# A change to a kernel

A Trainium2 kernel in raw Bass. Each change is traced through the code before it is run; then its result is given, and at the end why.

## The inputs

From the reference program:

~~~python
kernel_name = 'mk_gnn_resnorm_d1_gnn_r8_0db782'
_drawn_inputs = setup_inputs
def setup_inputs(seed: int=0):
    np.random.seed(seed)
    _w = jnp.asarray
    def _rec_inputs():
        import jax
        import jax.numpy as jnp
        _gk = jax.random.key(seed)
        x = -0.0001006 + 1 * jax.random.normal(jax.random.fold_in(_gk, 1), (6250, 96), jnp.float32)
        src = jax.random.randint(jax.random.fold_in(_gk, 2), (100000,), 0, 6250, jnp.int32)
        dst = jax.random.randint(jax.random.fold_in(_gk, 3), (100000,), 0, 6250, jnp.int32)
        _o = jnp.argsort(dst, stable=True)
        src = src[_o]
        dst = dst[_o]
        edge_attr_96 = 5.93493e-05 + 1.00006 * jax.random.normal(jax.random.fold_in(_gk, 11), (100000, 96), jnp.float32)
        return (x, src, dst, edge_attr_96)
    x, src, dst, edge_attr_96 = _rec_inputs()
    def _L0_gnn_setup():
        import jax, jax.numpy as jnp
        import numpy as np
        N_NODES = 6250
        N_EDGES = 100000
        IN_DIM = 96
        NUM_HEADS = 8
        HEAD_DIM = IN_DIM // NUM_HEADS
        key = jax.random.key(seed)
        ks = jax.random.split(key, 11)
        s = 1.0 / np.sqrt(IN_DIM)
        return {'x': jax.random.normal(ks[0], (N_NODES, IN_DIM), dtype=jnp.float32), 'edge_index': jax.random.randint(ks[1], (2, N_EDGES), 0, N_NODES, dtype=jnp.int64), 'edge_attr': jax.random.normal(ks[2], (N_EDGES, IN_DIM), dtype=jnp.float32), 'Wq': jax.random.normal(ks[3], (IN_DIM, IN_DIM), dtype=jnp.float32) * s, 'bq': jax.random.normal(ks[4], (IN_DIM,), dtype=jnp.float32) * s, 'Wk': jax.random.normal(ks[5], (IN_DIM, IN_DIM), dtype=jnp.float32) * s, 'bk': jax.random.normal(ks[6], (IN_DIM,), dtype=jnp.float32) * s, 'We': jax.random.normal(ks[7], (IN_DIM, IN_DIM), dtype=jnp.float32) * s, 'be': jax.random.normal(ks[8], (IN_DIM,), dtype=jnp.float32) * s, 'Wv': jax.random.normal(ks[9], (IN_DIM, IN_DIM), dtype=jnp.float32) * s, 'bv': jax.random.normal(ks[10], (IN_DIM,), dtype=jnp.float32) * s}
    _L0_gnn_all = _L0_gnn_setup()
    _L0_gnn_in = {k: v for k, v in _L0_gnn_all.items() if k in ('Wq', 'bq', 'Wk', 'bk', 'We', 'be', 'Wv', 'bv')}
    del _L0_gnn_all
    return {'x': x, 'src': src, 'dst': dst, 'edge_attr_96': edge_attr_96, 'L0_gnn_Wq': _L0_gnn_in['Wq'], 'L0_gnn_bq': _L0_gnn_in['bq'], 'L0_gnn_Wk': _L0_gnn_in['Wk'], 'L0_gnn_bk': _L0_gnn_in['bk'], 'L0_gnn_We': _L0_gnn_in['We'], 'L0_gnn_be': _L0_gnn_in['be'], 'L0_gnn_Wv': _L0_gnn_in['Wv'], 'L0_gnn_bv': _L0_gnn_in['bv']}
def setup_inputs(seed=0):
    import zlib
    import numpy as np
    out = dict(_drawn_inputs(seed))
    spreads = {}
    factors = {}
    for name, (base, spread) in spreads.items():
        noise = np.random.default_rng([zlib.crc32(name.encode()), seed]).standard_normal(out[name].shape)
        drawn = base * np.exp(spread * noise) if base else spread * noise
        out[name] = jnp.asarray(drawn.astype(out[name].dtype))
    for name, factor in factors.items():
        out[name] = (out[name] * factor).astype(out[name].dtype)
    return out
~~~

## The kernel

This version passes the check below. Parts that the changes do not touch are left out, as marked.

~~~python
import concourse.bass as bass
from concourse import mybir
from contextlib import ExitStack
P = 128
N = 6250
E = 100000
D = 96
H = 8
HD = D // H
DA = D + 1
T = 8
GE = T * P
NB = 96
TAIL_TILES = (8, 4, 2)
NG = NB + len(TAIL_TILES)
NW = -(-N // P)
NR = (NW + 1) * P
ML = D + H
EPS_Z = 1e-6
EPS_LN = 1e-5
U = 8
TURNS = NB // U
XG = 4
KV_CHUNKS = (4, 6, 10, 10, 8, 6, 4, 2)
Q_CHUNKS = (10, 10, 10, 10, 5, 5)
OT = NW
QB = 5
QW = 42
QR = 3 * QW
PW = QW
BG = 4
NBLK = NB // BG + 1
BC = 3
BW = BC * P
BT = 2 * BG
NX = NR + 4 * P
BLOCK_STEPS = 11
BLOCK_PLACES = {(0, 1): 0, (0, 2): 1, (0, 3): 2, (0, 4): 3, (0, 5): 4, (1, 0): 5, (1, 1): 6, (2, 0): 7, (2, 1): 8, (2, 2): 9,
                (2, 3): 10, (2, 4): 11}
PK, PT0 = 1, 4
PE_EDGES = (T - PT0) * P
OH, OH_FIRST = 14, 12
XP_CHUNKS = 5
OH_SHARE = 7
def chunked(sizes):
    return [(sum(sizes[:c]), size) for c, size in enumerate(sizes)]
def lap(r, k, ring):
    return (U // ring) * r + k // ring + 1
def gnn_program(nc, xT, ones, xrows, src, src_picked, dst_group, dst_tile, eaT, w_node, w_edge, out):
    f32, bf16, i32 = mybir.dt.float32, mybir.dt.bfloat16, mybir.dt.int32
    ALU, ACT, AX = mybir.AluOpType, mybir.ActivationFunctionType, mybir.AxisListType
    kv_table = nc.dram_tensor("kv_table", (NR, 2 * D), f32, kind="Internal").ap()
    q_table = nc.dram_tensor("q_table", (NR, 3 * D), bf16, kind="Internal").ap()
    rel_table = nc.dram_tensor("rel_table", (NG, GE), bf16, kind="Internal").ap()
    range_table = nc.dram_tensor("range_table", (2, NG, 2), f32, kind="Internal").ap()
    acc_table = nc.dram_tensor("acc_table", (NR, ML), f32, kind="Internal").ap()
    ctx = ExitStack()
    with ctx:
        def sb(name, shape, dt):
            return ctx.enter_context(nc.sbuf_tensor(name, shape, dt))
        def ps(name, shape, dt):
            return ctx.enter_context(nc.psum_tensor(name, shape, dt))
        sems = []
        def sem(name):
            sems.append(ctx.enter_context(nc.semaphore(name)))
            return sems[-1]
        wn = sb("wn", [DA, 3 * D], f32)
        we = sb("we", [DA, D], f32)
        xt = sb("xt", [P, NR], f32)
        kv = sb("kv", [P, U, T, 2 * D], f32)
        kv_stage = kv[:].rearrange("p s t f -> p (s t) f")[:, 0:NR // P]
        q_parts = sb("q_parts", [P, NR // P, 3, D], bf16)
        q_rest = sb("q_rest", [P, 2, QB, D], f32)
        blank = sb("blank", [P, BW], bf16)
        xg = sb("xg", [P, XG, T, D], f32)
# ... lines 76 to 93 left out
        node_id = sb("node_id", [P, 1], f32)
        node_row = sb("node_row", [P, P], f32)
        src_wide = sb("src_wide", [P, PE_EDGES], i32)
        src_short = sb("src_short", [P, PE_EDGES], mybir.dt.int16)
        node_of = sb("node_of", [P, NW], f32)
        onehot = xg[:].rearrange("p k t d -> p (k t d)").bitcast(bf16).rearrange("p (s e) -> p s e", e=PE_EDGES)
        x_nodes = xt[:, 0:NW * D].rearrange("p (t d) -> p t d", d=D)
        onehot_more = xt[:, NW * D:NW * D + (OH - OH_FIRST) * PE_EDGES // 2].bitcast(bf16).rearrange(
            "p (s e) -> p s e", e=PE_EDGES)
        x_edges = xt[0:DA, NR - PE_EDGES:NR]
        idx = sb("idx", [P, U, T], i32)
        ea = sb("ea", [DA, 2, GE], f32)
        rel = sb("rel", [P, 4, GE], bf16)
        qwin = sb("qwin", [P, 2, 2, D], bf16)
        pick = sb("pick", [P, 2, GE], bf16)
        place = sb("place", [P, 2, T, PW], f32)
# ... lines 110 to 125 left out
        psQ = ps("psQ", [P, 2, 512], f32)
        psA = ps("psA", [P, 512], f32)
        ps_pick = ps("ps_pick", [P, 512], f32)
        psI = ps("psI", [P, 512], f32)
        psW = ps("psW", [P, 512], f32)
        ps_ids = psI[:, 0:P]
        ps_wt = psW[:, 0:T * H]
        kv_banks = [psE[:, 0], psE[:, 1], psA[:], ps_pick[:]]
        turn_banks, conv_banks = [psE[:, 1], ps_pick[:], psQ[:, 0], psQ[:, 1]], [psA[:], psW[:, :]]
# ... lines 135 to 137 left out
        ids_made, ids_up, zero_set = sem("ids_made"), sem("ids_up"), sem("zero_set")
# ... lines 139 to 147 left out
        ea_in = [sem(f"ea_in{i}") for i in range(2)]
# ... lines 149 to 156 left out
        e_done, q_done, sum_done = sem("e_done"), sem("q_done"), sem("sum_done")
        pick_done, place_done = sem("pick_done"), sem("place_done")
        qk_done, qke_done, logit_done = sem("qk_done"), sem("qke_done"), sem("logit_done")
        clip_done, msg_done = sem("clip_done"), sem("msg_done")
        exp_done, wt_done = sem("exp_done"), sem("wt_done")
        last_root = sem("last_root")
        log_done, fin_done = sem("log_done"), sem("fin_done")
        x_in, x_hi, x_rest, x_mid, x_parts = sem("x_in"), sem("x_hi"), sem("x_rest"), sem("x_mid"), sem("x_parts")
        src_in, src_cast, oh_made, oh_used = sem("src_in"), sem("src_cast"), sem("oh_made"), sem("oh_used")
        picked_up, pconv_mm, pconv_up = sem("picked_up"), sem("pconv_mm"), sem("pconv_up")
        gathers_begun, stores_begun = sem("gathers_begun"), sem("stores_begun")
        def tiles(at):
            return TAIL_TILES[at - NB] if at >= NB else T
        def onehot_of(t):
            return onehot[:, t % OH] if t % OH < OH_FIRST else onehot_more[:, t % OH - OH_FIRST]
        def onehots(k):
            return range(OH_SHARE * (k - 1), OH_SHARE * k)
        def engine_turns(eng, body):
            for at in range(2 * U):
                body(at // U, at % U, at)
            with eng.Fori(2, TURNS - 1) as r:
                for k in range(U):
                    body(r, k, 2 * U + k)
            for at in range(NB - U, NG + 1):
                body(at // U, at % U, at)
        def edge_pass(first):
            def pooled(at):
                if not first or at < 2 * U or at % U != PK:
                    return tiles(at)
                return PT0 if at < NB else 0
            def load_rel(eng, r, k):
                eng.dma_start(rel[:, k % 4], rel_table[bass.ds(U * r + k, 1), :].broadcast_to([P, GE])
                              ).then_inc(rel_in[k % 4], 16)
            def load_idx(eng, g):
                eng.dma_start(idx[:, g % U], src[g]).then_inc(idx_in[g % U], 16)
            def load_ea(eng, r, k):
                eng.dma_start(ea[0:D, k % 2], eaT[bass.ds(U * r + k, 1)].rearrange("o d e -> (o d) e")
                              ).then_inc(ea_in[k % 2], 16)
            def load_windows(eng, r, k):
                _, bases = nc.values_load_multi_w_load_instructions(
                    qbase_int[0:1, bass.ds(2 * U * r + 2 * k, 2)], engines=[eng.engine], min_val=0, max_val=NR - QW)
                for h in range(2):
                    eng.dma_start(qwin[0:QR, k % 2, h],
                                  q_table[bass.ds(bases[h], QW), :].rearrange("p (s d) -> (p s) d", s=3)
                                  ).then_inc(qwin_in[k % 2], 16)
            with nc.Block() as block:
# ... lines 203 to 232 left out
                    def first_loads():
                        sp.wait_ge(rel_out, 16)
                        for g in range(3):
                            load_rel(sp, 0, g)
                        for g in range(2):
                            load_ea(sp, 0, g)
# ... lines 239 to 251 left out
                    def load_rows(q, half):
                        base = sp.value_load(block_int[0:1, bass.ds(q, 1)], min_val=0, max_val=NR - P)
                        sp.dma_start(xb[:, half].rearrange("p t d -> p (t d)"),
                                     xrows[bass.ds(base, BW), :].rearrange("(p t) d -> p (t d)", p=P)
                                     ).then_inc(xb_in[half], 16)
                    def store_rows(q, half, at):
                        base = sp.value_load(block_int[0:1, bass.ds(q, 1)], min_val=0, max_val=NR - P)
                        if at >= 2 * BG:
                            sp.wait_ge(ob_out, 16 * q)
                            sp.sem_inc(stores_begun, 1)
                        sp.wait_ge(fin_done, BC * q + BC)
                        sp.dma_start(out[bass.ds(base, BW), :].rearrange("(p t) d -> p (t d)", p=P),
                                     ob[:, half].rearrange("p t d -> p (t d)")).then_inc(ob_out, 16)
# ... lines 265 to 336 left out
                def _(pe):
# ... lines 338 to 366 left out
                    def to_edges_q(r, k, at):
                        g = U * r + k
                        pe.wait_ge(qwin_in[k % 2], 32 * lap(r, k, 2))
                        pe.wait_ge(pick_done, g + 1)
                        if at >= 1:
                            pe.wait_ge(qk_done, g)
                        for t in range(tiles(at)):
                            last = nc.tensor.matmul(
                                psQ[:, t % 2, t // 2 * D:(t // 2 + 1) * D],
                                pick[0:QR, k % 2, t * P:(t + 1) * P], qwin[0:QR, k % 2, t // (T // 2)],
                                start=True, stop=True)
                        last.then_inc(q_done, 1)
                    def to_edges_e(r, k, at):
                        g = U * r + k
                        pe.wait_ge(ea_in[k % 2], 16 * lap(r, k, 2))
                        if at >= 1:
                            pe.wait_ge(qke_done, g)
                        for t in range(tiles(at)):
                            last = nc.tensor.matmul(
                                psE[:, t % 2, t // 2 * D:(t // 2 + 1) * D],
                                ea[:, k % 2, t * P:(t + 1) * P], we[:], start=True, stop=True)
                        last.then_inc(e_done, 1)
                    def pick_nodes(r, k):
                        if k == 1:
                            pe.wait_ge(pconv_up, 2 * r - 1)
                        for t in onehots(k):
                            pe.wait_ge(oh_made, NW * r - NW + t + 1)
                            for s in range(3):
                                last = nc.tensor.matmul(ps_pick[0:D, 0:PE_EDGES], q_parts[:, t, s], onehot_of(t),
                                                        start=(t == 0 and s == 0), stop=(t == NW - 1 and s == 2))
                            last.then_inc(oh_used, 1)
                    def convert_picked(r, half):
                        if half == 0:
                            pe.wait_ge(picked_up, r - 1)
                        else:
                            pe.wait_ge(pconv_up, 2 * r - 2)
                        for j in range(2):
                            last = nc.tensor.matmul(ps_pick[:, j * 2 * D:(j + 1) * 2 * D],
                                                    x_edges[:, (2 * half + j) * P:(2 * half + j + 1) * P],
                                                    wn[:, 0:2 * D], start=True, stop=True)
                        last.then_inc(pconv_mm, 1)
                    def turn_block(q, half, chunks):
                        pe.wait_ge(block_up, q + 1)
                        nodes = accT[:, half, 0:chunks * P].rearrange("f (p t) -> f t p", t=chunks)
                        for t in range(chunks):
                            last = nc.tensor.transpose(psA[:, t * ML:(t + 1) * ML], nodes[:, t], identity[0:ML, 0:ML])
                        last.then_inc(block_turned, 1)
                    def block_offsets(q):
                        return nc.values_load_multi_w_load_instructions(
                            offsets_int[0:1, bass.ds((BT + 1) * q, BT + 1)], engines=[mybir.EngineType.PE],
                            min_val=0, max_val=BW - PW)[1]
                    at_offsets = []
                    def products(r, k, at):
# ... lines 420 to 422 left out
                        if first and BG <= at < NG and at % BG == 0:
                            turn_block(U // BG * r + k // BG - 1, 1 - k // BG, BC)
                        converts = first and k == 0 and 2 * U <= at <= NB
                        if converts:
                            convert_picked(r, 0)
                        if at + 1 < NG:
                            to_edges_q(r, k + 1, at + 1)
                        if converts:
                            convert_picked(r, 1)
                        if at + 1 < NG:
                            to_edges_e(r, k + 1, at + 1)
                        if first and k >= 1 and U <= at < NB:
                            pick_nodes(r, k)
                        if at < NG:
                            s = k % 2
                            pe.wait_ge(place_done, g + 1)
# ... lines 439 to 457 left out
                            last.then_inc(sum_done, 1)
                        if first and at == U - 1:
                            pe.wait_ge(x_parts, XP_CHUNKS)
                            pe.sem_inc(oh_used, 1)
                    if first:
                        pe.wait_ge(ids_up, 2)
                        for n in range(2 * XG):
                            pe.wait_ge(xg_in[n // 2], 16 * T)
# ... lines 466 to 471 left out
                        def convert(g):
                            turned_x = xt[0:DA, g * GE:(g + 1) * GE]
                            for b in range(T // 2):
                                n = T // 2 * g + b
                                if n >= 2:
                                    pe.wait_ge(conv_up, n - 1)
                                if b % 2 == 0:
                                    pe.wait_ge(turned_up, 2 * g + b // 2 + 1)
                                for j in range(2):
                                    last = nc.tensor.matmul(conv_banks[n % 2][:, j * 2 * D:(j + 1) * 2 * D],
                                                            turned_x[:, (2 * b + j) * P:(2 * b + j + 1) * P],
                                                            wn[:, 0:2 * D], start=True, stop=True)
                                last.then_inc(conv_mm, 1)
                        for g in range(XG - 1):
                            convert(g)
                        pe.wait_ge(turned_up, 2 * XG)
                    to_edges_e(0, 0, 0)
                    to_edges_q(0, 0, 0)
                    if first:
                        convert(XG - 1)
# ... lines 492 to 500 left out
                def _(act):
# ... lines 502 to 517 left out
                        def leading(n):
                            act.wait_ge(q_mm, n + 1)
                            nc.scalar.activation(
                                q_parts[:, n * QB:(n + 1) * QB, 0],
                                q_banks[n % 4][:, 0:QB * D].rearrange("p (j f) -> p j f", j=QB), ACT.Copy,
                                scale=float(HD) ** -0.5).then_inc(q_hi, 1)
# ... lines 524 to 545 left out
                    def x_chunk(tensor, c):
                        each = -(-NW // XP_CHUNKS)
                        return tensor[:, c * each:min(c * each + each, NW)]
                    def leading_x(c):
                        if c == 0:
                            act.wait_ge(q_out, 16 * len(Q_CHUNKS))
                            act.wait_ge(x_in, 16)
                        nc.scalar.activation(x_chunk(q_parts, c)[:, :, 0], x_chunk(x_nodes, c), ACT.Copy
                                             ).then_inc(x_hi, 1)
                    def middle_x(c):
                        act.wait_ge(x_rest, c + 1)
                        nc.scalar.activation(x_chunk(q_parts, c)[:, :, 1], x_chunk(x_nodes, c), ACT.Copy
                                             ).then_inc(x_mid, 1)
                    def keep_picked(r, half, at):
                        act.wait_ge(pconv_mm, 2 * r - 3 + half)
                        t0 = (PT0 if at < NB else 0) + 2 * half
                        nc.scalar.activation(
                            kv[:, PK, t0:t0 + 2],
                            ps_pick[:, 0:4 * D].rearrange("p (j f) -> p j f", j=2), ACT.Copy).then_inc(pconv_up, 1)
                    def block_rstd(q, count):
                        act.wait_ge(block_steps, BLOCK_STEPS * q + 7)
                        nc.scalar.activation(spread[:, 1, 0:count], spread[:, 0, 0:count], ACT.Ln).then_inc(log_done, 1)
                        act.wait_ge(log_done, q + 1)
                        nc.scalar.activation(spread[:, 2, 0:count], spread[:, 1, 0:count], ACT.Exp, scale=-0.5
                                             ).then_inc(block_root, 1)
                    def weights(r, k, at):
# ... lines 572 to 574 left out
                        if first and 3 <= at < 3 + XP_CHUNKS:
                            middle_x(at - 3)
                        converts = first and k == 0 and 2 * U <= at <= NB
                        if converts:
                            act.wait_ge(oh_used, NW * r - NW + 1)
                            nc.scalar.activation(x_edges[0:D], ps_pick[0:D, 0:PE_EDGES], ACT.Copy).then_inc(picked_up, 1)
                        if first and BG <= at < NG and at % BG == 0:
                            act.wait_ge(sum_done, g)
                            nc.scalar.activation(accT[:, 1 - k // BG], psA[0:ML, 0:BW], ACT.Copy).then_inc(block_up, 1)
                        if converts:
                            keep_picked(r, 0, at)
                            keep_picked(r, 1, at)
                        if at < NG:
                            act.wait_ge(clip_done, g + 1)
                            if at >= 1:
# ... lines 590 to 597 left out
                                                 ACT.Exp).then_inc(wt_done, 1)
                        if first and BG <= at < NG and at % BG == 1:
                            block_rstd(U // BG * r + k // BG - 1, BC)
                        if at + 3 < NG:
                            load_rel(act, r, k + 3)
                        if at + 2 < NG:
                            load_ea(act, r, k + 2)
                            load_windows(act, r, k + 2)
                        if at + U < NG and not (first and at < XG):
                            act.dma_start(idx[:, k], src[bass.ds(g + U, 1)].rearrange("o p t -> (o p) t")
                                          ).then_inc(idx_in[k], 16)
                    act.sem_inc(pconv_up, 1)
                    engine_turns(act, weights)
                    if first:
                        act.wait_ge(sum_done, NG)
                        nc.scalar.activation(accT[:, 0, 0:P], psA[0:ML, 0:P], ACT.Copy).then_inc(block_up, 1)
                        block_rstd(NBLK - 1, 1)
                    else:
# ... lines 616 to 620 left out
                def _(dve):
                    chained = [0]
                    def link(ins):
                        chained[0] += 1
                        ins.then_inc(tables_chain, 1)
                        dve.wait_ge(tables_chain, chained[0])
                    if first:
                        dve.wait_ge(ids_made, 3)
                        nc.vector.tensor_copy(ps_ids, node_row[:]).then_inc(ids_up, 1)
                        nc.vector.tensor_scalar(identity[:], node_row[:], node_id[:], None, ALU.is_equal
                                                ).then_inc(ids_up, 1)
                        nc.vector.memset(blank[:], 0.0).then_inc(zero_set, 1)
                        dve.wait_ge(dst_in, 32)
                        halves = dstg[:].rearrange("g (h e) -> g h e", h=2)
# ... lines 635 to 721 left out
                    def make_pick(r, k, at):
                        g = U * r + k
                        dve.wait_ge(rel_in[k % 4], 16 * lap(r, k, 4))
                        if at >= 2:
                            dve.wait_ge(q_done, g - 1)
                        nc.vector.tensor_scalar(pick[0:QR, k % 2], rel[0:QR, k % 4], query_id[0:QR], None,
                                                ALU.is_equal).then_inc(pick_done, 1)
                    def make_place(r, k, at):
                        g = U * r + k
                        nt = tiles(at)
                        if at >= 2:
                            dve.wait_ge(sum_done, g - 1)
                        nc.vector.tensor_tensor(
                            place[:, k % 2, 0:nt], ps_ids[:, 0:PW].unsqueeze(1).broadcast_to([P, nt, PW]),
                            rel_tile[:, bass.ds(g * T, nt)].unsqueeze(2).broadcast_to([P, nt, PW]),
                            ALU.is_equal).then_inc(place_done, 1)
                    def x_chunk(tensor, c):
                        each = -(-NW // XP_CHUNKS)
                        return tensor[:, c * each:min(c * each + each, NW)]
                    def rest_x(c):
                        dve.wait_ge(x_hi, c + 1)
                        nc.vector.tensor_tensor(x_chunk(x_nodes, c), x_chunk(x_nodes, c), x_chunk(q_parts, c)[:, :, 0],
                                                ALU.subtract).then_inc(x_rest, 1)
                    def last_x(c):
                        dve.wait_ge(x_mid, c + 1)
                        nc.vector.tensor_tensor(x_chunk(q_parts, c)[:, :, 2], x_chunk(x_nodes, c),
                                                x_chunk(q_parts, c)[:, :, 1], ALU.subtract).then_inc(x_parts, 1)
                    def make_onehots(r, k):
                        if k == 1:
                            dve.wait_ge(oh_used, NW * r - NW + 1)
                            dve.wait_ge(src_in, 16 * r)
                            nc.vector.tensor_copy(src_short[:], src_wide[:]).then_inc(src_cast, 1)
                            dve.wait_ge(src_cast, r)
                        for t in onehots(k):
                            if t >= OH:
                                dve.wait_ge(oh_used, NW * r - NW + t - OH + 2)
                            nc.vector.tensor_scalar(onehot_of(t), src_short[:], node_of[:, t:t + 1], None,
                                                    ALU.is_equal).then_inc(oh_made, 1)
                    def block_step(n, q, half, count, rows_in, lap_of_rows):
                        if n == 0:
                            dve.wait_ge(block_turned, q + 1)
                        elif n < BLOCK_STEPS:
                            dve.wait_ge(block_steps, BLOCK_STEPS * q + n)
                        sums = psA[:, 0:count * ML].rearrange("p (t f) -> p t f", t=count)
                        y, held, rz = yb[:, 0:count], slice(0, count), rzb[:, :, 0:count]
                        if n == 0:
                            last = nc.vector.tensor_scalar(rz[:, 0], sums[:, :, D:ML], EPS_Z, None, ALU.add)
                        if n == 1:
                            last = nc.vector.reciprocal(rz[:, 1], rz[:, 0])
                        if n == 2:
                            last = nc.vector.tensor_tensor(
                                y.rearrange("p t (h d) -> p t h d", h=H),
                                sums[:, :, 0:D].rearrange("p t (h d) -> p t h d", h=H),
                                rz[:, 1].unsqueeze(3).broadcast_to([P, count, H, HD]), ALU.mult)
                        if n == 3:
                            dve.wait_ge(rows_in, 16 * lap_of_rows)
                            last = nc.vector.tensor_tensor(y, y, xb[:, half] if count == BC else xlast[:], ALU.add)
                        if n == 4:
                            for t in range(count):
                                last = nc.vector.bn_stats(bn[:, t], yb[:, t])
                        if n == 5:
                            dve.sem_inc(stats_seen, 1)
                            for t in range(count):
                                last = nc.vector.bn_aggr(stat[:, t], bn[:, t])
                        if n == 6:
                            last = nc.vector.tensor_scalar(spread[:, 0, held], stat[:, held, 1], EPS_LN, None, ALU.add)
                        if n == 7:
                            dve.wait_ge(block_root, q + 1)
                            last = nc.vector.tensor_tensor(spread[:, 3, held], spread[:, 2, held], spread[:, 2, held],
                                                           ALU.mult)
                        if n == 8:
                            last = nc.vector.tensor_tensor(spread[:, 3, held], spread[:, 3, held], spread[:, 0, held],
                                                           ALU.mult)
                        if n == 9:
                            last = nc.vector.tensor_scalar(spread[:, 4, held], spread[:, 3, held], -0.5, 1.5,
                                                           ALU.mult, ALU.add)
                        if n == 10:
                            last = nc.vector.tensor_tensor(spread[:, 5, held], spread[:, 2, held], spread[:, 4, held],
                                                           ALU.mult)
                        if n < BLOCK_STEPS:
                            last.then_inc(block_steps, 1)
                        else:
                            dve.wait_ge(block_steps, BLOCK_STEPS * q + BLOCK_STEPS)
                            for t in range(count):
                                nc.vector.tensor_scalar(ob[:, half, t], yb[:, t], stat[:, t, 0:1], spread[:, 5, t:t + 1],
                                                        ALU.subtract, ALU.mult).then_inc(fin_done, 1)
                    def arithmetic(r, k, at):
# ... lines 809 to 812 left out
                        nt = tiles(at)
                        def between(place):
                            step = BLOCK_PLACES.get((at % BG, place))
                            if not first or at < BG or step is None:
                                return
                            if step == BLOCK_STEPS and at >= 3 * BG:
                                dve.wait_ge(ob_out, 16 * (U // BG) * r + 16 * (k // BG) - 32)
                            block_step(step, U // BG * r + k // BG - 1, 1 - k // BG, BC, xb_in[1 - k // BG], r + k // BG)
                        if first and U <= at < NB and k >= 1:
                            make_onehots(r, k)
                        dve.wait_ge(q_done, g + 1)
                        if at >= 1:
                            dve.wait_ge(qke_done, g)
                        if first and at < XG:
                            dve.wait_ge(conv_up, T // 2 * (k + 1))
                        else:
                            fills = r if first and k < XG else r + 1
                            if first and k == PK and at >= 2 * U:
                                if at < NB:
                                    dve.wait_ge(kv_in[k], 16 * (PT0 * r + T - PT0))
                                dve.wait_ge(pconv_up, 2 * r - 1)
                            else:
                                dve.wait_ge(kv_in[k], 16 * (T * fills - (T - nt)))
                        by_bank = dict(b=2, t=nt // 2)
                        nc.vector.tensor_tensor(
# ... lines 838 to 889 left out
        def next_pass():
            nc.all_engine_barrier(sems_to_clear=range(sems[0].num, sems[-1].num + 1))
# ... lines 892 to 902 left out
                def _(sp):
                    sp.dma_start(hsum, acc_table[0:NW * P, :].rearrange("(p t) f -> p t f", p=P)).then_inc(w_in, 16)
                    sp.dma_start(xr, xrows[0:NW * P, :].rearrange("(p t) f -> p t f", p=P)).then_inc(we_in, 16)
                    sp.wait_ge(fin_done, 1)
                    sp.dma_start(out[0:NW * P, :].rearrange("(p t) f -> p t f", p=P), y).then_inc(kv_out, 16)
                    sp.wait_ge(kv_out, 16)
                @block.scalar
                def _(act):
                    act.wait_ge(log_done, 1)
                    nc.scalar.activation(y2, y, ACT.Square).then_inc(last_root, 1)
                    act.wait_ge(log_done, 2)
                    nc.scalar.activation(st[:, 3], st[:, 2], ACT.Sqrt).then_inc(last_root, 1)
# ... lines 915 to 917 left out
                    def link(ins):
                        chained[0] += 1
                        ins.then_inc(tables_chain, 1)
                        dve.wait_ge(tables_chain, chained[0])
# ... lines 922 to 950 left out
def kernel(x, src, dst, edge_attr_96, L0_gnn_Wq, L0_gnn_bq, L0_gnn_Wk, L0_gnn_bk, L0_gnn_We, L0_gnn_be,
# ... lines 952 to 989 left out
    args = [nc.dram_tensor(n, a.shape, mybir.dt.from_np(a.dtype), kind="ExternalInput").ap()
            for n, a in arrays.items()]
    out = nc.dram_tensor("out", (NX, D), mybir.dt.float32, kind="ExternalOutput").ap()
# ... lines 993 to 996 left out
~~~

## The check

Each version is built for the chip and then run in the instruction-level simulator with its race detector on. The run must end, and the outputs must be finite and agree with the reference within bounds. A version can fail by a data race, a semaphore race, a deadlock, NaN or inf, wrong values, a read of memory that it has not written, or a refusal by the build. The simulator fills memory that was never written with NaN and refuses most reads of bytes that still belong to an earlier tile. The race detector takes semaphore waits and drains, with what follows from them, as order. Queue order serves between TensorE's matmuls and transposes, except in the row-tile case below; on another engine it does not order a compute instruction's write after an earlier compute instruction's read, whatever the distance. It also counts as data races, when nothing orders them, two engines on one PSUM bank and 32-partition quadrant, reads included; two matmuls from different row tiles of one tiling mode into one bank and quadrant; and two Pool instructions in which different Q7 cores both read or both write the same 16 partitions, the cores being counted from each operand's start partition. A wait on an engine's compute instruction covers its earlier compute instructions. Most reads of SBUF or PSUM bytes last written under another tensor's name are refused, padding included.

## Change 1, to the kernel above

~~~diff
--- before.py
+++ after.py
@@ -37,11 +37,13 @@
 BLOCK_STEPS = 11
 BLOCK_PLACES = {(0, 1): 0, (0, 2): 1, (0, 3): 2, (0, 4): 3, (0, 5): 4, (1, 0): 5, (1, 1): 6, (2, 0): 7, (2, 1): 8, (2, 2): 9,
                 (2, 3): 10, (2, 4): 11}
-PK, PT0 = 1, 4
-PE_EDGES = (T - PT0) * P
-OH, OH_FIRST = 14, 12
+PK, PT0 = 1, 3
+PT = T - PT0
+PE_EDGES = PT * P
+PICK_CHUNKS = (12, 13, 12, 12)
+SEGS = len(PICK_CHUNKS) * PT
+OH_FIRST, OH_NEXT = 9, 12
 XP_CHUNKS = 5
-OH_SHARE = 7
 def chunked(sizes):
     return [(sum(sizes[:c]), size) for c, size in enumerate(sizes)]
 def lap(r, k, ring):
@@ -96,10 +98,14 @@
         src_wide = sb("src_wide", [P, PE_EDGES], i32)
         src_short = sb("src_short", [P, PE_EDGES], mybir.dt.int16)
         node_of = sb("node_of", [P, NW], f32)
-        onehot = xg[:].rearrange("p k t d -> p (k t d)").bitcast(bf16).rearrange("p (s e) -> p s e", e=PE_EDGES)
+        onehot = xg[:].rearrange("p k t d -> p (k t d)")[:, 0:OH_FIRST * PE_EDGES // 2].bitcast(bf16).rearrange(
+            "p (s e) -> p s e", e=PE_EDGES)
         x_nodes = xt[:, 0:NW * D].rearrange("p (t d) -> p t d", d=D)
-        onehot_more = xt[:, NW * D:NW * D + (OH - OH_FIRST) * PE_EDGES // 2].bitcast(bf16).rearrange(
+        onehot_next = xt[:, NW * D:NW * D + (OH_NEXT - OH_FIRST) * PE_EDGES // 2].bitcast(bf16).rearrange(
             "p (s e) -> p s e", e=PE_EDGES)
+        onehot_last = xt[:, 0:max(PICK_CHUNKS) * PE_EDGES // 2].bitcast(bf16).rearrange("p (s e) -> p s e", e=PE_EDGES)
+        parts = sb("parts", [P, len(PICK_CHUNKS), PT, 3, D], bf16)
+        identity_short = sb("identity_short", [P, P], bf16)
         x_edges = xt[0:DA, NR - PE_EDGES:NR]
         idx = sb("idx", [P, U, T], i32)
         ea = sb("ea", [DA, 2, GE], f32)
@@ -126,9 +132,8 @@
         psQ = ps("psQ", [P, 2, 512], f32)
         psA = ps("psA", [P, 512], f32)
         ps_pick = ps("ps_pick", [P, 512], f32)
-        psI = ps("psI", [P, 512], f32)
+        ps_turn = ps("ps_turn", [P, 512], f32)
         psW = ps("psW", [P, 512], f32)
-        ps_ids = psI[:, 0:P]
         ps_wt = psW[:, 0:T * H]
         kv_banks = [psE[:, 0], psE[:, 1], psA[:], ps_pick[:]]
         turn_banks, conv_banks = [psE[:, 1], ps_pick[:], psQ[:, 0], psQ[:, 1]], [psA[:], psW[:, :]]
@@ -162,15 +167,21 @@
         last_root = sem("last_root")
         log_done, fin_done = sem("log_done"), sem("fin_done")
         x_in, x_hi, x_rest, x_mid, x_parts = sem("x_in"), sem("x_hi"), sem("x_rest"), sem("x_mid"), sem("x_parts")
-        src_in, src_cast, oh_made, oh_used = sem("src_in"), sem("src_cast"), sem("oh_made"), sem("oh_used")
+        src_in, src_cast, oh_made = sem("src_in"), sem("src_cast"), sem("oh_made")
+        picked, parts_up, picks_turned = sem("picked"), sem("parts_up"), sem("picks_turned")
         picked_up, pconv_mm, pconv_up = sem("picked_up"), sem("pconv_mm"), sem("pconv_up")
         gathers_begun, stores_begun = sem("gathers_begun"), sem("stores_begun")
         def tiles(at):
             return TAIL_TILES[at - NB] if at >= NB else T
-        def onehot_of(t):
-            return onehot[:, t % OH] if t % OH < OH_FIRST else onehot_more[:, t % OH - OH_FIRST]
-        def onehots(k):
-            return range(OH_SHARE * (k - 1), OH_SHARE * k)
+        def chunk_tiles(c):
+            return range(sum(PICK_CHUNKS[:c]), sum(PICK_CHUNKS[:c + 1]))
+        def onehot_of(c, n):
+            if c % 2:
+                return onehot_last[:, n]
+            return onehot[:, n] if n < OH_FIRST else onehot_next[:, n - OH_FIRST]
+        def segments(k):
+            at = 5 * (k // 2) + 3 * (k % 2)
+            return [(s // PT, s % PT) for s in range(at, at + 3 - k % 2)]
         def engine_turns(eng, body):
             for at in range(2 * U):
                 body(at // U, at % U, at)
@@ -376,33 +387,54 @@
                                 pick[0:QR, k % 2, t * P:(t + 1) * P], qwin[0:QR, k % 2, t // (T // 2)],
                                 start=True, stop=True)
                         last.then_inc(q_done, 1)
-                    def to_edges_e(r, k, at):
+                    def to_edges_e(r, k, at, half):
                         g = U * r + k
-                        pe.wait_ge(ea_in[k % 2], 16 * lap(r, k, 2))
-                        if at >= 1:
-                            pe.wait_ge(qke_done, g)
-                        for t in range(tiles(at)):
+                        nt = tiles(at)
+                        if half == 0:
+                            pe.wait_ge(ea_in[k % 2], 16 * lap(r, k, 2))
+                            if at >= 1:
+                                pe.wait_ge(qke_done, g)
+                        for t in range(nt // 2 * half, nt // 2 * (half + 1)):
                             last = nc.tensor.matmul(
                                 psE[:, t % 2, t // 2 * D:(t // 2 + 1) * D],
                                 ea[:, k % 2, t * P:(t + 1) * P], we[:], start=True, stop=True)
-                        last.then_inc(e_done, 1)
-                    def pick_nodes(r, k):
-                        if k == 1:
-                            pe.wait_ge(pconv_up, 2 * r - 1)
-                        for t in onehots(k):
-                            pe.wait_ge(oh_made, NW * r - NW + t + 1)
-                            for s in range(3):
-                                last = nc.tensor.matmul(ps_pick[0:D, 0:PE_EDGES], q_parts[:, t, s], onehot_of(t),
-                                                        start=(t == 0 and s == 0), stop=(t == NW - 1 and s == 2))
-                            last.then_inc(oh_used, 1)
-                    def convert_picked(r, half):
-                        if half == 0:
-                            pe.wait_ge(picked_up, r - 1)
+                        if half == 1:
+                            last.then_inc(e_done, 1)
+                    def pick_segment(r, c, j, at):
+                        if c > 0 or j > 0:
+                            pe.wait_ge(parts_up, SEGS * r - SEGS + PT * c + j)
+                        elif at >= 2 * U:
+                            pe.wait_ge(pconv_up, 3 * r - 4)
+                        for n, t in enumerate(chunk_tiles(c)):
+                            if j == 0:
+                                pe.wait_ge(oh_made, NW * r - NW + t + 1)
+                            last = nc.tensor.matmul(ps_pick[:, 0:3 * D], onehot_of(c, n)[:, j * P:(j + 1) * P],
+                                                    q_parts[:, t].rearrange("p s d -> p (s d)"),
+                                                    start=(n == 0), stop=(n == PICK_CHUNKS[c] - 1))
+                        last.then_inc(picked, 1)
+                    def turn_picks(r, at):
+                        if at >= 2 * U:
+                            pe.wait_ge(pconv_up, 3 * r - 3)
+                        for j in range(PT):
+                            if j == 0:
+                                pe.wait_ge(parts_up, SEGS * r - 1)
+                            if j == PT - 1:
+                                pe.wait_ge(parts_up, SEGS * r)
+                            bank, at_col = (ps_turn, j * P) if j < 4 else (ps_pick, 0)
+                            for n in range(3 * len(PICK_CHUNKS)):
+                                last = nc.tensor.matmul(bank[0:D, at_col:at_col + P], parts[:, n // 3, j, n % 3],
+                                                        identity_short[:], start=(n == 0),
+                                                        stop=(n == 3 * len(PICK_CHUNKS) - 1))
+                            if j == 3 or j == PT - 1:
+                                last.then_inc(picks_turned, 1)
+                    def convert_picked(r, part):
+                        if part < 2:
+                            pe.wait_ge(picked_up, 2 * r - 3 + part)
                         else:
-                            pe.wait_ge(pconv_up, 2 * r - 2)
-                        for j in range(2):
-                            last = nc.tensor.matmul(ps_pick[:, j * 2 * D:(j + 1) * 2 * D],
-                                                    x_edges[:, (2 * half + j) * P:(2 * half + j + 1) * P],
+                            pe.wait_ge(pconv_up, 3 * r - 5)
+                        bank = ps_pick if part == 1 else ps_turn
+                        for n, j in enumerate(range(2 * part, min(2 * part + 2, PT))):
+                            last = nc.tensor.matmul(bank[:, n * 2 * D:(n + 1) * 2 * D], x_edges[:, j * P:(j + 1) * P],
                                                     wn[:, 0:2 * D], start=True, stop=True)
                         last.then_inc(pconv_mm, 1)
                     def turn_block(q, half, chunks):
@@ -423,16 +455,26 @@
                         if first and BG <= at < NG and at % BG == 0:
                             turn_block(U // BG * r + k // BG - 1, 1 - k // BG, BC)
                         converts = first and k == 0 and 2 * U <= at <= NB
+                        picks = first and U <= at < NB
                         if converts:
                             convert_picked(r, 0)
+                            convert_picked(r, 1)
                         if at + 1 < NG:
                             to_edges_q(r, k + 1, at + 1)
-                        if converts:
-                            convert_picked(r, 1)
+                        if picks:
+                            pick_segment(r, *segments(k)[0], at)
                         if at + 1 < NG:
-                            to_edges_e(r, k + 1, at + 1)
-                        if first and k >= 1 and U <= at < NB:
-                            pick_nodes(r, k)
+                            to_edges_e(r, k + 1, at + 1, 0)
+                        if picks:
+                            pick_segment(r, *segments(k)[1], at)
+                        if converts and at < NB:
+                            convert_picked(r, 2)
+                        if at + 1 < NG:
+                            to_edges_e(r, k + 1, at + 1, 1)
+                        if picks and k % 2 == 0:
+                            pick_segment(r, *segments(k)[2], at)
+                        if picks and k == U - 1:
+                            turn_picks(r, at)
                         if at < NG:
                             s = k % 2
                             pe.wait_ge(place_done, g + 1)
@@ -458,7 +500,6 @@
                             last.then_inc(sum_done, 1)
                         if first and at == U - 1:
                             pe.wait_ge(x_parts, XP_CHUNKS)
-                            pe.sem_inc(oh_used, 1)
                     if first:
                         pe.wait_ge(ids_up, 2)
                         for n in range(2 * XG):
@@ -485,7 +526,8 @@
                         for g in range(XG - 1):
                             convert(g)
                         pe.wait_ge(turned_up, 2 * XG)
-                    to_edges_e(0, 0, 0)
+                    to_edges_e(0, 0, 0, 0)
+                    to_edges_e(0, 0, 0, 1)
                     to_edges_q(0, 0, 0)
                     if first:
                         convert(XG - 1)
@@ -556,12 +598,25 @@
                         act.wait_ge(x_rest, c + 1)
                         nc.scalar.activation(x_chunk(q_parts, c)[:, :, 1], x_chunk(x_nodes, c), ACT.Copy
                                              ).then_inc(x_mid, 1)
-                    def keep_picked(r, half, at):
-                        act.wait_ge(pconv_mm, 2 * r - 3 + half)
-                        t0 = (PT0 if at < NB else 0) + 2 * half
+                    def keep_parts(r, c, j):
+                        act.wait_ge(picked, SEGS * r - SEGS + PT * c + j + 1)
+                        nc.scalar.activation(parts[:, c, j], ps_pick[:, 0:3 * D].rearrange("p (s d) -> p s d", s=3),
+                                             ACT.Copy).then_inc(parts_up, 1)
+                    def keep_turned(r):
+                        act.wait_ge(picks_turned, 2 * r - 1)
+                        nc.scalar.activation(x_edges[0:D, 0:4 * P], ps_turn[0:D, :], ACT.Copy).then_inc(picked_up, 1)
+                        act.wait_ge(picks_turned, 2 * r)
+                        nc.scalar.activation(x_edges[0:D, 4 * P:PT * P], ps_pick[0:D, 0:P], ACT.Copy
+                                             ).then_inc(picked_up, 1)
+                    def keep_picked(r, part, at):
+                        act.wait_ge(pconv_mm, 3 * r - 5 + part)
+                        t0 = (PT0 if at < NB else 0) + 2 * part
+                        count = min(2, PT - 2 * part)
+                        bank = ps_pick if part == 1 else ps_turn
                         nc.scalar.activation(
-                            kv[:, PK, t0:t0 + 2],
-                            ps_pick[:, 0:4 * D].rearrange("p (j f) -> p j f", j=2), ACT.Copy).then_inc(pconv_up, 1)
+                            kv[:, PK, t0:t0 + count],
+                            bank[:, 0:count * 2 * D].rearrange("p (j f) -> p j f", j=count), ACT.Copy
+                            ).then_inc(pconv_up, 1)
                     def block_rstd(q, count):
                         act.wait_ge(block_steps, BLOCK_STEPS * q + 7)
                         nc.scalar.activation(spread[:, 1, 0:count], spread[:, 0, 0:count], ACT.Ln).then_inc(log_done, 1)
@@ -575,15 +630,13 @@
                         if first and 3 <= at < 3 + XP_CHUNKS:
                             middle_x(at - 3)
                         converts = first and k == 0 and 2 * U <= at <= NB
+                        picks = first and U <= at < NB
                         if converts:
-                            act.wait_ge(oh_used, NW * r - NW + 1)
-                            nc.scalar.activation(x_edges[0:D], ps_pick[0:D, 0:PE_EDGES], ACT.Copy).then_inc(picked_up, 1)
+                            keep_picked(r, 0, at)
+                            keep_picked(r, 1, at)
                         if first and BG <= at < NG and at % BG == 0:
                             act.wait_ge(sum_done, g)
                             nc.scalar.activation(accT[:, 1 - k // BG], psA[0:ML, 0:BW], ACT.Copy).then_inc(block_up, 1)
-                        if converts:
-                            keep_picked(r, 0, at)
-                            keep_picked(r, 1, at)
                         if at < NG:
                             act.wait_ge(clip_done, g + 1)
                             if at >= 1:
@@ -598,15 +651,25 @@
                                                  ACT.Exp).then_inc(wt_done, 1)
                         if first and BG <= at < NG and at % BG == 1:
                             block_rstd(U // BG * r + k // BG - 1, BC)
+                        if picks:
+                            keep_parts(r, *segments(k)[0])
                         if at + 3 < NG:
                             load_rel(act, r, k + 3)
                         if at + 2 < NG:
                             load_ea(act, r, k + 2)
+                        if picks:
+                            keep_parts(r, *segments(k)[1])
+                        if converts and at < NB:
+                            keep_picked(r, 2, at)
+                        if at + 2 < NG:
                             load_windows(act, r, k + 2)
                         if at + U < NG and not (first and at < XG):
                             act.dma_start(idx[:, k], src[bass.ds(g + U, 1)].rearrange("o p t -> (o p) t")
                                           ).then_inc(idx_in[k], 16)
-                    act.sem_inc(pconv_up, 1)
+                        if picks and k % 2 == 0:
+                            keep_parts(r, *segments(k)[2])
+                        if picks and k == U - 1:
+                            keep_turned(r)
                     engine_turns(act, weights)
                     if first:
                         act.wait_ge(sum_done, NG)
@@ -626,8 +689,9 @@
                         dve.wait_ge(tables_chain, chained[0])
                     if first:
                         dve.wait_ge(ids_made, 3)
-                        nc.vector.tensor_copy(ps_ids, node_row[:]).then_inc(ids_up, 1)
                         nc.vector.tensor_scalar(identity[:], node_row[:], node_id[:], None, ALU.is_equal
+                                                ).then_inc(ids_up, 1)
+                        nc.vector.tensor_scalar(identity_short[:], node_row[:], node_id[:], None, ALU.is_equal
                                                 ).then_inc(ids_up, 1)
                         nc.vector.memset(blank[:], 0.0).then_inc(zero_set, 1)
                         dve.wait_ge(dst_in, 32)
@@ -732,7 +796,7 @@
                         if at >= 2:
                             dve.wait_ge(sum_done, g - 1)
                         nc.vector.tensor_tensor(
-                            place[:, k % 2, 0:nt], ps_ids[:, 0:PW].unsqueeze(1).broadcast_to([P, nt, PW]),
+                            place[:, k % 2, 0:nt], node_row[:, 0:PW].unsqueeze(1).broadcast_to([P, nt, PW]),
                             rel_tile[:, bass.ds(g * T, nt)].unsqueeze(2).broadcast_to([P, nt, PW]),
                             ALU.is_equal).then_inc(place_done, 1)
                     def x_chunk(tensor, c):
@@ -746,17 +810,20 @@
                         dve.wait_ge(x_mid, c + 1)
                         nc.vector.tensor_tensor(x_chunk(q_parts, c)[:, :, 2], x_chunk(x_nodes, c),
                                                 x_chunk(q_parts, c)[:, :, 1], ALU.subtract).then_inc(x_parts, 1)
-                    def make_onehots(r, k):
-                        if k == 1:
-                            dve.wait_ge(oh_used, NW * r - NW + 1)
-                            dve.wait_ge(src_in, 16 * r)
+                    def make_onehots(r, k, at):
+                        c = (k // 2 + 1) % len(PICK_CHUNKS)
+                        tiles_now = chunk_tiles(c)[0:6] if k % 2 == 0 else chunk_tiles(c)[6:]
+                        if k == U - 2:
+                            dve.wait_ge(src_in, 16 * r + 16)
                             nc.vector.tensor_copy(src_short[:], src_wide[:]).then_inc(src_cast, 1)
-                            dve.wait_ge(src_cast, r)
-                        for t in onehots(k):
-                            if t >= OH:
-                                dve.wait_ge(oh_used, NW * r - NW + t - OH + 2)
-                            nc.vector.tensor_scalar(onehot_of(t), src_short[:], node_of[:, t:t + 1], None,
-                                                    ALU.is_equal).then_inc(oh_made, 1)
+                            dve.wait_ge(src_cast, r + 1)
+                        if k < U - 2 and k % 2 == 0 and (c > 1 or at >= 2 * U):
+                            dve.wait_ge(picked, SEGS * r - SEGS + PT * (c - 1) if c > 1 else SEGS * r - SEGS)
+                        if k == U - 2 and at >= U:
+                            dve.wait_ge(picked, SEGS * r - SEGS + 3 * PT)
+                        for t in tiles_now:
+                            nc.vector.tensor_scalar(onehot_of(c, t - chunk_tiles(c)[0]), src_short[:], node_of[:, t:t + 1],
+                                                    None, ALU.is_equal).then_inc(oh_made, 1)
                     def block_step(n, q, half, count, rows_in, lap_of_rows):
                         if n == 0:
                             dve.wait_ge(block_turned, q + 1)
@@ -818,8 +885,8 @@
                             if step == BLOCK_STEPS and at >= 3 * BG:
                                 dve.wait_ge(ob_out, 16 * (U // BG) * r + 16 * (k // BG) - 32)
                             block_step(step, U // BG * r + k // BG - 1, 1 - k // BG, BC, xb_in[1 - k // BG], r + k // BG)
-                        if first and U <= at < NB and k >= 1:
-                            make_onehots(r, k)
+                        if first and (U <= at < NB and k < U - 2 or at < NB - U and k >= U - 2):
+                            make_onehots(r, k, at)
                         dve.wait_ge(q_done, g + 1)
                         if at >= 1:
                             dve.wait_ge(qke_done, g)
@@ -830,7 +897,7 @@
                             if first and k == PK and at >= 2 * U:
                                 if at < NB:
                                     dve.wait_ge(kv_in[k], 16 * (PT0 * r + T - PT0))
-                                dve.wait_ge(pconv_up, 2 * r - 1)
+                                dve.wait_ge(pconv_up, 3 * r - 3 if at < NB else 3 * r - 4)
                             else:
                                 dve.wait_ge(kv_in[k], 16 * (T * fills - (T - nt)))
                         by_bank = dict(b=2, t=nt // 2)
~~~

### Trace

1. Hunks in order.
- Constants: `PT0` 4→3, `PT` 5, `PE_EDGES` 640, `PICK_CHUNKS` (12,13,12,12), `SEGS` 20, `OH_FIRST` 9, `OH_NEXT` 12.
- SBUF: `onehot` over `xg`; `onehot_next` and `onehot_last` over `xt`; new `parts` and `identity_short`.
- PSUM: `psI` becomes `ps_turn`, and `ps_ids` goes.
- Semaphores: `oh_used` goes; `picked`, `parts_up`, `picks_turned` come. New helpers `chunk_tiles`, `onehot_of`, `segments`.
- PE: `to_edges_e` in halves, `pick_segment`, `turn_picks`, three-part `convert_picked`; new order in `products`.
- PE prologue: the `oh_used` increment goes, and `to_edges_e` is called twice.
- ACT: `keep_parts`, `keep_turned`, three-part `keep_picked`; new order in `weights`; the initial `pconv_up` increment goes.
- DVE: `identity_short`, `node_row` in `make_place`, new `make_onehots`, its call condition, and the `pconv_up` wait values.

2. Footprints. `NW` = 49 and `NR` = 6400. `onehot` takes 9·320 = 2880 of 3072 f32 columns of `xg`. `onehot_next` takes `xt` columns 4704 to 5664. `x_edges` starts at 6400−640 = 5760. `onehot_last` takes 13·320 = 4160 columns, inside `x_nodes` (4704). The three views over `xt` and `x_edges` do not meet, except `onehot_last` over `x_nodes`, taken up in step 8.

3. Operands. `pick_segment` multiplies a bf16 [128,128] one-hot slice by a bf16 [128,288] row of `q_parts` into 288 columns of `ps_pick`, inside one bank. `turn_picks` sums 12 bf16 products into `bank[0:D, at_col:at_col + P]`. Its groups run one after another, so a later `start` clears only written-bits of finished groups, and the Trainium skill's PSUM page says data is kept. `make_place` now has two SBUF inputs starting at partition 0, which is legal on VectorE. `node_row` is read after `ids_made` 3.

4. Segment counts. `segments(0)` is s = 0,1,2; `segments(1)` is 3,4; `segments(7)` is 18,19. Chunk c is picked at k = 2c and 2c+1, 20 segments a turn. At r=1 segment 4 waits for `parts_up` 4, which are segments 0 to 3. `turn_picks` waits 19 before j=0 and 20 before it writes `ps_pick` for j=4. `picks_turned` goes 1,2 at r=1, matching `keep_turned`'s 2r−1 and 2r.

5. One-hot counts. Chunk 0 for turn r+1 is built at k=6,7 of turn r, chunk 1 at k=0,1, chunk 2 at k=2,3, chunk 3 at k=4,5. The sum is 49, so `NW * r - NW + t + 1` is in order. Reuse at k=2 waits `picked` ≥ 20(r−1)+5, which is all of chunk 0; k=4 waits +10, and k=6 waits +15. At k=0 from at=16, the wait is 20(r−1), the whole earlier turn. These close on `if k < U - 2 and k % 2 == 0` and `if k == U - 2 and at >= U`.

6. Conversion counts. For r=2, `convert_picked` 0 and 1 wait `picked_up` 1 and 2; `keep_picked` waits `pconv_mm` 1,2,3. Part 2 waits `pconv_up` 1 before it reuses `ps_turn`. The first pick of the turn waits 3r−4 = 2, so `ps_pick` has been read. Turns 2 to 11 give 30 increments, and turn 12 adds two, so 3r−4 = 32 at at=97 is met in number. By arithmetic the counts fit; whether each increment can be issued depends on the order inside each queue.

7. Order at at=16 (r=2, k=0), where `converts` is true for the first time. Also 16 % `BG` = 0, so the block handling runs in the same trip.
 PE in `products` issues first:
 `turn_block(U // BG * r + k // BG - 1, 1 - k // BG, BC)`, so q = 2·2+0−1 = 3. Its first line is `pe.wait_ge(block_up, q + 1)`, which is 4. Only afterwards come `convert_picked(r, 0)` and `convert_picked(r, 1)`, whose last matmuls increment `pconv_mm` to 1 and 2.
 Who supplies `block_up` 4? ACT increments it in `weights` at at = 4, 8, 12 and 16, once each. The total check: at = 4..96 gives 24, plus the final copy gives 25 = `NBLK`, matching the last block q=24. So no spare increment exists, and the fourth is the one at at=16.
 ACT in `weights` at at=16 now runs, in this order:
 `if converts: keep_picked(r, 0, at); keep_picked(r, 1, at)`, and after it `act.wait_ge(sum_done, g)` with the `accT` copy `.then_inc(block_up, 1)`.
 `keep_picked(2, 0, 16)` begins with `act.wait_ge(pconv_mm, 3 * r - 5 + part)` = 1.
 Is there an earlier `pconv_mm` increment? `convert_picked` is called only under `converts`, first true at at=16, so the value is 0. ACT waits for PE's `convert_picked`, PE waits in `turn_block` for ACT's `block_up`, and each is behind the other in its own in-order queue. Before the change the `block_up` copy stood ahead of both `keep_picked` calls, and what stood ahead of the copy waited only for picks of the earlier turn. The cycle is new.
 Could a hidden line break it? Lines 420-422 and 572-574 precede these blocks, and the order between the quoted blocks is printed in full on both engines.

8. Earlier places. At at=8, `make_onehots(1, 0, 8)` writes `onehot_last` over `x_nodes` with no wait of its own, while `last_x` reads `x_nodes` on the same engine. DVE's queue order does not close a write after a read. The calls of `last_x` lie in left-out lines of arithmetic; if they precede the clip of at=7, the later wait for ACT's exponentials would cover them. This stays possible only.
 The loader of `src_wide` is left out too. The wait moves from `16 * r` at k=1 to `16 * r + 16` at k=6 of the turn before, and whether the load is issued early enough cannot be seen. A miss there would also be a hang.
 The `src_short` rewrite at k=6 follows reads at k=5, with DVE's waits for ACT between them in left-out lines.

9. Second trip test of the cycle: the Fori body for r=3 has the same order, with `turn_block` waiting 6 and `keep_picked` waiting 4. The static last trip at at=96 has it as well. The first meeting is at=16, on every schedule.

10. Weighing. The circular wait between `turn_block` and `keep_picked` is certain from printed lines. The `x_nodes` overwrite is an earlier possible race but rests on unseen lines. The forecast is that the kernel deadlocks at group 16 of the first pass, with PE at `block_up` 4 and ACT at `pconv_mm` 1.

Verdict before the run: it deadlocks (chance of passing: 3 in 100).

### Result

The version deadlocked.

~~~text
DeadlockException: Deadlock detected!
simulate(): machine quiescent with 13 timeline(s) still parked — deadlock:
  Core 0: PE waits for ACT, ACT waits for PE.
  The program has branches, so an instruction said to be still to come may never run.
  Core 0: PE is stuck at I-3148 (Matmult, kernel.py:444): block_up (Sem162) is 3 and must be >= 4. ACT I-6070 (Activation, kernel.py:639) would add 1, but comes 4 instructions after I-6062, where ACT is stuck; 6 more instructions would add to it.
  Core 0: ACT is stuck at I-6062 (Activation, kernel.py:616): pconv_mm (Sem200) is 0 and must be >= 1. PE I-3155 (Matmult, kernel.py:437) would add 1, but comes 5 instructions after I-3148, where PE is stuck; 7 more instructions would add to it.
  Core 0: SP is stuck at I-13252 (FusedRegOps, just before kernel.py:274): fin_done (Sem187) is 9 and must be >= 12. DVE I-7914 (TensorScalarPtr, kernel.py:873) would add 1, but comes 84 instructions after I-7747, where DVE is stuck; 16 more
~~~

## Trying a fix

Step 7 already found this: the message has PE in `turn_block` with `block_up` at 3 of 4, and ACT in `keep_picked` with `pconv_mm` at 0 of 1. The SP line, cut in print, follows from it. A repair must put the `block_up` copy before both `keep_picked` calls.

~~~diff
--- before.py
+++ after.py
@@ -632,10 +632,10 @@
                         converts = first and k == 0 and 2 * U <= at <= NB
                         picks = first and U <= at < NB
+                        if first and BG <= at < NG and at % BG == 0:
+                            act.wait_ge(sum_done, g)
+                            nc.scalar.activation(accT[:, 1 - k // BG], psA[0:ML, 0:BW], ACT.Copy).then_inc(block_up, 1)
                         if converts:
                             keep_picked(r, 0, at)
                             keep_picked(r, 1, at)
-                        if first and BG <= at < NG and at % BG == 0:
-                            act.wait_ge(sum_done, g)
-                            nc.scalar.activation(accT[:, 1 - k // BG], psA[0:ML, 0:BW], ACT.Copy).then_inc(block_up, 1)
                         if at < NG:
                             act.wait_ge(clip_done, g + 1)
~~~

The copy now needs only `sum_done` 16, which PE gave in the trip before, so `block_up` reaches 4, `turn_block` passes and `convert_picked` raises `pconv_mm`. No count or space changes. The later waits, `pconv_up` 3 at group 17 and 32 at group 97, are met in order. What the deadlock may have hidden is a race on `x_nodes` under `onehot_last`, or a wrong tail in left-out lines; both seem less likely than a pass. Chance of passing: 77 in 100.

The patched version passed the check.

The run confirms the cause and the forecast: moving one block cures the cycle, though the patched version was not run on a chip. It gives up only the change's early place for `keep_picked`, which again follows the `sum_done` wait and the copy. "A repair must put" is too strong: on PE, `turn_block` could instead follow `convert_picked(r, 0)` and `convert_picked(r, 1)`, which do not wait for `block_up`; no run tested that.

## Why change 1 failed

The deciding rule comes from the code and the message: a wait holds back everything behind it in its engine's stream. Before the change, the copy's place ahead of both `keep_picked` calls kept the streams from crossing. The Trainium skill's PSUM page calls ScalarE's queue strict FIFO and says TensorE's matmuls start in program order, so a chip would hang too (not run).

The trace in hindsight. The trace's forecast was right, and step 7 decided it. One detail of step 1 is false: the removed `oh_used` increment stood in `products` under `if first and at == U - 1:`, not in the PE prologue; nothing later rests on it.

Step 8 rested on left-out lines. The patched version keeps `onehot_last` over `x_nodes` and the earlier `src_in` wait unchanged, so its clean run settles both doubts for the simulator: neither a race with `last_x` nor a hang on the load of `src_wide` was reported.

To carry over. When a change moves a block that waits for another engine ahead of a block that signals an engine on which that wait depends, directly or through others, write the wait and increment order of each engine in that chain for one trip in which both blocks run, here at=16 with PE and ACT, and look for a cycle.
